# A change to a kernel

A Trainium2 kernel in raw Bass. Each change is traced through the code before it is run; then its result is given, and at the end why.

## The inputs

From the reference program:

~~~python
kernel_name = 'mk_audio_tower_d1_tok_audfeat256_r4_a5d4a3'
~~~

The reference program's inputs, by name, type and shape:

~~~text
x: float32 [64, 750, 64]
L0_tok_A_log: float32 [3, 64, 64]
L0_tok_D: float32 [3, 64]
L0_tok_W_dbc: float32 [3, 129, 64]
L0_tok_W_dt: float32 [3, 64, 1]
L0_tok_b_dt: float32 [3, 64]
L0_attn_W1: float32 [128, 64]
L0_attn_b1: float32 [128]
L0_attn_W_ih: float32 [192, 128]
L0_attn_b_ih: float32 [192]
L0_attn_W_hh: float32 [192, 64]
L0_attn_b_hh: float32 [192]
L0_ffn_router_w: float32 [8, 64]
L0_ffn_w1: float32 [8, 64, 64]
L0_ffn_b1: float32 [8, 64]
L0_ffn_w2: float32 [8, 64, 64]
L0_ffn_b2: float32 [8, 64]
~~~

## The kernel

This version passes the check below. Parts that the changes do not touch are left out, as marked.

~~~python
import concourse.bass as bass
from concourse import mybir
from contextlib import ExitStack
FP32 = mybir.dt.float32
BF16 = mybir.dt.bfloat16
ALU = mybir.AluOpType
ACT = mybir.ActivationFunctionType
HALF = 64
PAIRS = 32
T = 5
COLS = T * PAIRS
SEQ = [750, 375, 187]
CHUNKS = [-(-s // T) for s in SEQ]
FIRST = [0, CHUNKS[0], CHUNKS[0] + CHUNKS[1]]
TOTAL = sum(CHUNKS)
# ... lines 16 to 26 stand in the diff
    ctx = ExitStack()
    with ctx:
        def sb(name, shape, dt=FP32):
            return ctx.enter_context(nc.sbuf_tensor(name, shape, dt))
        def ps(name, shape):
# ... lines 32 to 56 stand in the diff
        sel = sb("sel", [128, 128], BF16)
# ... lines 58 to 72 stand in the diff
            for l in range(3):
                a, b = FIRST[l] + 2, FIRST[l] + CHUNKS[l] - 4
                if l == 2:
                    b -= 1
                n = (b - a + 1) // 3
                out.append(("loop", a, n))
                nxt = FIRST[l + 1] + 2 if l < 2 else TOTAL + 2
                out += [("one", p) for p in range(a + 3 * n, nxt)]
            return out
# ... lines 82 to 90 left out
                    _, a, n = item
                    with eng.Fori(0, n) as i:
                        turn[0] = i
                        for j in range(3):
                            period(i * 3 + (a + j), (a + j) % 3, layers(a + j), a + j)
        def wait(eng, s, value, least):
            if least > 0:
                eng.wait_ge(s, value)
        def snap(eng, v):
# ... lines 100 to 123 stand in the diff
                wait(sp, S["s_dd"], used, c0 - 2)
                sp.dma_start(xin[k][:], xT[bass.ds(at_c, 1), :, :].rearrange("c p n -> (c p) n")).then_inc(s_xt[k], 16)
            def load_y(c, c0, l):
                n, n0 = c - FIRST[l], c0 - FIRST[l]
                chunks = min(2, CHUNKS[l - 1] - 2 * n0)
                at_row, at_x = snap(sp, n * (2 * COLS)), snap(sp, n * 2)
                stored = snap(sp, (n * 2 + (FIRST[l - 1] + chunks)) * 80)
                x_stored = snap(sp, (n * 2 + chunks) * 16)
                used = snap(sp, c - FIRST[1])
                wait(sp, S["s_xs"], used, c0 - FIRST[1])
                sp.wait_ge(s_y[0], stored)
                sp.wait_ge(s_y[1], stored)
                if l == 2:
                    sp.wait_ge(S["s_x1s"], x_stored)
                rows = y_dram[l - 1].rearrange("t p f -> (t p) f")
                sp.dma_start(yld[:, 0:chunks * YT // 2, :],
                             rows[bass.ds(at_row, chunks * COLS), :].rearrange("(i r) f -> r i f", r=YROWS)).then_inc(S["s_yl"], 16)
                sp.dma_start(xprev[:, 0:chunks, :],
                             x_dram[l - 1][bass.ds(at_x, chunks), :, :].rearrange("c p n -> p c n")).then_inc(S["s_xp"], 16)
            def store_x(c, c0, l):
                at_c, there = snap(sp, c - FIRST[l]), snap(sp, c - (FIRST[1] - 1))
                sp.wait_ge(S["s_xin"], there)
                sp.dma_start(x_dram[l][bass.ds(at_c, 1), :, :].rearrange("c p n -> (c p) n"), xin[c0 % 3][:]).then_inc(S["s_x1s"], 16)
# ... lines 147 to 164 stand in the diff
                l = ls[3]
                if ls[4] == 0:
                    load_x(p + 3, p0 + 3, (p0 + 3) % 3)
                if ls[4]:
                    load_y(p + 3, p0 + 3, ls[4])
                if l is not None and l > 0:
                    store_x(c, c0, l)
                if l is not None:
# ... lines 173 to 199 stand in the diff
                        wait(pool, S["s_h"], p * SLOTS + (s - 1), p0 * SLOTS + s - 1)
                        nc.gpsimd.tensor_tensor(now, now, before, ALU.mult).then_inc(S["s_u"], 1)
# ... lines 202 to 215 stand in the diff
                for s in range(SLOTS):
                    t, es = s // 2, slice(32 * (s % 2), 32 * (s % 2) + 32)
                    if ls[1] is not None:
                        n = p * SLOTS + (s + 1)
                        dve.wait_ge(S["s_dxb"], n)
                        if s == 0:
# ... lines 222 to 237 stand in the diff
                        pairs = xprev[:].rearrange("p v (t n) -> p (v t) n", t=T)
                        nc.vector.tensor_tensor(xin[k][:].rearrange("p (t n) -> p t n", t=T), pairs[:, 0:2 * T:2, :], pairs[:, 1:2 * T:2, :],
# ... lines 240 to 342 stand in the diff
                            if s < SLOTS - 1 and ls[1] is not None:
                                dx_broadcast(p, p0, k, s + 1)
# ... lines 345 to 401 stand in the diff
GC = SEQ[2] // GS
GN = GS * PAIRS
NTOK = SEQ[2] * PAIRS
GROUP = 512
NG = -(-NTOK // GROUP)
TOK = NG * GROUP
TILES = GROUP // 128
PIECE_AT = (0, 2, 4, 6, 8, 9)
PIECES = len(PIECE_AT)
SEQS = 2 * PAIRS
E8 = 8
EPS = 1e-5
def tail(nc, io):
    ctx = ExitStack()
    with ctx:
        def sb(name, shape, dt=FP32):
            return ctx.enter_context(nc.sbuf_tensor(name, shape, dt))
        def ps(name, shape):
            return ctx.enter_context(nc.psum_tensor(name, shape, FP32))
        def sem(name):
            return ctx.enter_context(nc.semaphore(name))
        hT = sb("hT", [128, TOK])
        xT = sb("xnT", [128, TOK])
# ... lines 425 to 436 left out
        zt = sb("gzt", [HALF, SEQS])
# ... lines 438 to 446 left out
        ident = sb("tident", [128, 128])
        ones = sb("ones64", [128, 128])
        dsk = sb("tdsk", [128, 3])
# ... lines 450 to 458 left out
        NT = NG * TILES * 2
# ... lines 460 to 465 left out
        r3 = sb("r3v", [128, NT])
        he = [sb(f"he{k}", [128, 4, GROUP]) for k in range(2)]
        pd = [sb(f"pd{k}", [128, E8, HALF]) for k in range(2)]
        rd = [sb(f"rd{k}", [128, HALF]) for k in range(2)]
        ob = [sb(f"ob{k}", [128, TILES, 128]) for k in range(2)]
        bank = [ps(f"bank{k}", [128, 512]) for k in range(8)]
        names = ("t_c t_z t_w t_y0 t_y1 t_tr t_h t_mean t_xc t_sq t_var t_sd t_rs t_xn t_h1 t_gel t_gxm t_gx t_pg t_pn t_rz t_gz t_rh t_rn t_nt t_hc t_b3 t_br "
                 "t_nb t_hs t_h4 t2_mean t2_xc t2_sq t2_var t2_sd t2_rs t2_xn t_rt t_cp t_lg t_q t_ex t_e1 t_eg t_ps t_pm t_rd t_ob t_o0 t_o1").split()
# ... lines 474 to 480 stand in the diff
                body(1, 1, 1)
                start = 2
            with eng.Fori(start // 2, n // 2) as j:
                for u in range(2):
                    body(j * 2 + u, u, start + u)
            if n % 2:
                body(n - 1, 0, n - 1)
        def skewed(eng, n, first, second):
            first(0, 0, 0)
            def both(i, k, i0):
# ... lines 491 to 494 left out
        def wait(eng, s, value, least):
            if least > 0:
                eng.wait_ge(S[s], value)
        def cols(i, n=GROUP, off=0):
            return bass.ds(i * n + off, n)
        @block.sync
        def _(sp):
            n = 0
            def load(dst, src):
                nonlocal n
                n += 1
                sp.dma_start(dst, src).then_inc(S["t_c"], 16)
            for b in range(2):
# ... lines 508 to 514 stand in the diff
            load(b1[:], io["b1"])
            load(wih[:], io["WihT"])
            load(ident[:], io["ident"])
            load(ones[:], io["ones64"])
            load(eb1[:], io["eb1"])
# ... lines 520 to 526 stand in the diff
                load(ew2[h, :, h], io["ew2"][b])
                load(w1t[h, b, :], io["W1T"])
                load(rw[h, b, :], io["rwT"])
                load(ew1[h, b, :, :], io["ew1"])
            assert n == NLOAD, n
            sp.wait_ge(S["t_b3"], 5)
            sp.dma_start(eb2r[:], eb2p[:]).then_inc(S["t_br"], 16)
            def load_y(i, k, i0, rows=GROUP):
                at, used = (i * GROUP, i - 1) if isinstance(i, int) else (sp.snap(i * GROUP), sp.snap(i - 1))
                wait(sp, "t_tr", used, i0 - 1)
                full = rows // 128
                sp.dma_start(yl[k][:, 0:full, :], yrows[bass.ds(at, full * 128), :].rearrange("(k r) f -> r k f", r=128)).then_inc(S[f"t_y{k}"], 16)
# ... lines 539 to 545 left out
            def out(i, k, i0):
                at = i * GROUP if isinstance(i, int) else sp.snap(i * GROUP)
                done = (i + 1) * (2 * TILES) if isinstance(i, int) else sp.snap((i + 1) * (2 * TILES))
                sp.wait_ge(S["t_ob"], done)
                sp.dma_start(io["out"][bass.ds(at, GROUP), :].rearrange("(k r) f -> r k f", r=128), ob[k][:]).then_inc(S[f"t_o{k}"], 16)
# ... lines 551 to 555 left out
        def _(pool):
# ... lines 557 to 560 left out
            nc.gpsimd.memset(hT[:, CHUNKS[2] * COLS:TOK], 0.0).then_inc(S["t_z"], 1)
            nc.gpsimd.memset(eps[:], EPS).then_inc(S["t_z"], 1)
            def add_state(i, k, i0):
                pool.wait_ge(S["t_hc"], i * 2 + 2)
                nc.gpsimd.tensor_tensor(hT[:, cols(i, GN)], hx[:].rearrange("p s n -> p (s n)"), hT[:, cols(i, GN)], ALU.add).then_inc(S["t_h4"], 1)
            run2(pool, GC, add_state)
            def copy(i, k, i0):
                pool.wait_ge(S["t2_xn"], i + 1)
                wait(pool, "t_ps", (i - 1) * 8, i0 - 1)
                nc.gpsimd.tensor_tensor(hcp[k][:], hT[:, cols(i)], xT[:, cols(i)], ALU.add).then_inc(S["t_cp"], 1)
            run2(pool, NG, copy)
        @block.vector
        def _(dve):
            dve.wait_ge(S["t_c"], NC_)
            dve.wait_ge(S["t_z"], 6)
            nc.vector.tensor_scalar(whh[:, 0:128], whh[:, 0:128], 0.5, None, ALU.mult).then_inc(S["t_w"], 1)
            nc.vector.tensor_scalar(whh[:, 128:192], whh[:, 128:192], 0.25, None, ALU.mult).then_inc(S["t_w"], 1)
            nc.vector.tensor_tensor(brz[:, 0:1], brz[:, 0:1], brz[:, 1:2], ALU.add).then_inc(S["t_w"], 1)
            nc.vector.tensor_scalar(bn[:, 1:2], bn[:, 1:2], 0.5, None, ALU.mult).then_inc(S["t_w"], 1)
            for v in range(3):
                nc.vector.tensor_copy(eb2p[:, v, :], eb2[:]).then_inc(S["t_b3"], 1)
                if v < 2:
                    dve.wait_ge(S["t_b3"], 2 * v + 1)
                    nc.vector.tensor_tensor(eb2[:], eb2[:], eb2p[:, v, :], ALU.subtract).then_inc(S["t_b3"], 1)
                    dve.wait_ge(S["t_b3"], 2 * v + 2)
            dve.wait_ge(S["t_w"], 4)
            nc.vector.tensor_copy(cn[:], bn[:, 1:2].broadcast_to([HALF, SEQS])).then_inc(S["t_w"], 1)
            nc.vector.memset(hs[1][:, GS - 1, :], 0.0).then_inc(S["t_w"], 1)
            def skip(i, k, i0):
                dve.wait_ge(S["t_tr"], i + 1)
                nc.vector.scalar_tensor_tensor(hT[:, cols(i)], hT[:, cols(i)], dsk[:, 2:3], bank[k][:],
                                               ALU.mult, ALU.add).then_inc(S["t_h"], 1)
            def center(pre):
                def body(i, k, i0):
                    dve.wait_ge(S[pre + "_mean"], i + 1)
                    nc.vector.tensor_tensor(xT[:, cols(i)], hT[:, cols(i)], bank[2 + k][:], ALU.subtract).then_inc(S[pre + "_xc"], 1)
                return body
            def scale(pre):
                def body(i, k, i0):
# ... lines 600 to 602 left out
                    nc.vector.tensor_tensor(xT[:, cols(i)], xT[:, cols(i)], sd[k][:], ALU.mult).then_inc(S[pre + "_xn"], 1)
# ... lines 604 to 615 left out
            def gru(i, k, i0):
                for s in range(GS):
                    m = i * GS + s
                    n_ps = bank[6 + (s + k) % 2][0:HALF, 0:SEQS]
                    before = hs[k][:, s - 1, :] if s else hs[1 - k][:, GS - 1, :]
                    dve.wait_ge(S["t_rz"], m + 1)
                    dve.wait_ge(S["t_pn"], m + 1)
                    nc.vector.scalar_tensor_tensor(nt[:], rt[:], 1.0, n_ps, ALU.add, ALU.mult).then_inc(S["t_rh"], 1)
                    dve.wait_ge(S["t_rh"], m + 1)
                    nc.vector.tensor_tensor(nt[:], nt[:], gn[k][:, s, :], ALU.add).then_inc(S["t_rn"], 1)
                    wait(dve, "t_hs", m, i0 * GS + s)
                    dve.wait_ge(S["t_gz"], m + 1)
                    nc.vector.scalar_tensor_tensor(za[:], zt[:], 1.0, before, ALU.add, ALU.mult).then_inc(S["t_q"], 1)
                    dve.wait_ge(S["t_nt"], m + 1)
                    nc.vector.scalar_tensor_tensor(nb[:], zt[:], 1.0, nt[:], ALU.subtract, ALU.mult).then_inc(S["t_nb"], 1)
                    dve.wait_ge(S["t_nb"], m + 1)
                    dve.wait_ge(S["t_q"], m + 1)
                    if s == 0:
                        wait(dve, "t_hc", (i - 1) * 2, (i0 - 1) * 2)
                    nc.vector.scalar_tensor_tensor(hs[k][:, s, :], za[:], 0.5, nb[:], ALU.mult, ALU.subtract).then_inc(S["t_hs"], 1)
# ... lines 636 to 652 left out
            nc.vector.tensor_tensor(pr[:], lg[:], bc(r1), ALU.subtract).then_inc(S["t_lg"], 1)
# ... lines 654 to 693 left out
        def _(act):
# ... lines 695 to 708 left out
            def norm(pre):
                square(pre)(0, 0, 0)
                def both(i, k, i0):
# ... lines 712 to 718 left out
            def gates(i, k, i0, piece):
# ... lines 720 to 723 left out
                else:
# ... lines 725 to 727 left out
                    rows, out, bias = (128, grz[k], brz) if piece < 4 else (HALF, gn[k], bn)
# ... lines 729 to 757 left out
            def experts(i, k, i0):
                for b in range(2):
                    for m in range(4):
# ... lines 761 to 764 left out
                        nc.scalar.activation(he[b][:, m, :], bank[m % 2][:], ACT.Gelu, bias=eb1[:, m:m + 1]).then_inc(S["t_eg"], 1)
            run2(act, NG, experts)
        @block.tensor
        def _(pe):
            pe.wait_ge(S["t_c"], NC_)
            pe.wait_ge(S["t_z"], 6)
            def transpose_y(i, k, i0):
                pe.wait_ge(S[f"t_y{k}"], (i - k) * 8 + (32 if i0 == NG - 1 else 16))
                wait(pe, "t_h", i - 1, i0 - 1)
                for t in range(TILES):
                    last = nc.tensor.transpose(bank[k][:, t * 128:(t + 1) * 128], yl[k][:, t, :], ident[:])
                last.then_inc(S["t_tr"], 1)
            def mean(pre, i, k, i0):
                if pre == "t":
                    pe.wait_ge(S["t_h"], i + 1)
                wait(pe, pre + "_xc", i - 1, i0 - 1)
                nc.tensor.matmul(bank[2 + k][:], ones[:], hT[:, cols(i)], start=True, stop=True).then_inc(S[pre + "_mean"], 1)
            def var(pre, i, k, i0):
                pe.wait_ge(S[pre + "_sq"], i + 1)
                wait(pe, pre + "_sd", i - 1, i0 - 1)
# ... lines 785 to 796 left out
            def both(i, k, i0):
# ... lines 798 to 806 left out
            def inputs(i, k, i0, piece):
                if piece < 2:
                    wait(pe, "t_gel", i * 2, i0 * 2)
                    nc.tensor.matmul(bank[piece][:, 0:GN], w1t[:, piece, :], xT[:, cols(i, GN)], start=True, stop=True).then_inc(S["t_h1"], 1)
                else:
                    if piece == 2:
                        pe.wait_ge(S["t_gel"], i * 2 + 2)
                    before = (-1, 0, 1, 2)[piece - 2]
                    wait(pe, "t_gx", i * 4 + before, i0 * 4 + before)
                    g, b = slice(0, 128) if piece < 4 else slice(128, 192), piece % 2
                    last = nc.tensor.matmul(bank[4 + b][0:128 if piece < 4 else HALF, 0:GN], wih[:, g], hg[b][:], start=True, stop=True)
                    last.then_inc(S["t_gxm"], 1)
            for piece in range(PIECES):
                inputs(0, 0, 0, piece)
            def gru(i, k, i0, more=True):
                for s in range(GS):
# ... lines 823 to 825 left out
                    before = hs[k][:, s - 1, :] if s else hs[1 - k][:, GS - 1, :]
                    if s == 0:
                        pe.wait_ge(S["t_gx"], i * 4 + 4)
                    wait(pe, "t_gz", m - 1, m0 - 1)
                    wait(pe, "t_rh", m - 1, m0 - 1)
                    nc.tensor.matmul(g_ps, ident[:], grz[k][:, s, :], start=True, stop=False)
                    nc.tensor.matmul(n_ps, ident[0:HALF, 0:HALF], cn[:], start=True, stop=False)
                    wait(pe, "t_hs", m, m0)
                    nc.tensor.matmul(g_ps, whh[:, 0:128], before, start=False, stop=True).then_inc(S["t_pg"], 1)
                    nc.tensor.matmul(n_ps, whh[:, 128:192], before, start=False, stop=True).then_inc(S["t_pn"], 1)
# ... lines 836 to 843 left out
            for n in range(NT // 2):
                last = nc.tensor.matmul(bank[4 + n // (NT // 4)][:, n % (NT // 4) * 2 * E8:(n % (NT // 4) + 1) * 2 * E8], xT[:, n * 128:(n + 1) * 128],
                                        rw[:].rearrange("p b e -> p (b e)"), start=True, stop=True)
            last.then_inc(S["t_rt"], 1)
            def up(i, b, m, i0):
                n, n0 = i * 8 + (b * 4 + m), i0 * 8 + b * 4 + m
                wait(pe, "t_eg", n - 1, n0 - 1)
                nc.tensor.matmul(bank[m % 2][:], ew1[:, b, m, :], xT[:, cols(i)], start=True, stop=True).then_inc(S["t_e1"], 1)
            def down_one(i, k, b, j, i0):
# ... lines 853 to 857 left out
                wait(pe, "t_ob", n - 1, n0 - 1)
# ... lines 859 to 862 left out
                for m in range(4):
                    last = nc.tensor.matmul(bank[4 + v][:, m * 128:(m + 1) * 128], he[b][:, m, j * 128:(j + 1) * 128], ew2[:, m, :], start=False, stop=(m == 3))
                last.then_inc(S["t_ps"], 1)
# ... lines 866 to 879 left out
def program(nc, io):
    io["y2"] = nc.dram_tensor("y2", [CHUNKS[2] * T, PAIRS, 128], FP32, kind="Internal").ap()
    io["x2"] = nc.dram_tensor("x2", [CHUNKS[2], 128, COLS], FP32, kind="Internal").ap()
    ssm(nc, io)
    tail(nc, io)
def kernel(**inputs):
    import numpy as np
    import ml_dtypes
    import concourse.bacc as bacc
    from concourse.bass_utils import run_bass_kernel_spmd
    inp = {k: np.asarray(v) for k, v in inputs.items()}
    c0 = CHUNKS[0]
# ... lines 892 to 912 stand in the diff
        "WihT": lay(inp["L0_attn_W_ih"].T),
        "bih": lay(inp["L0_attn_b_ih"].reshape(3, HALF, 1)),
        "WhhT": lay(inp["L0_attn_W_hh"].T),
        "bhh": lay(inp["L0_attn_b_hh"].reshape(3, HALF, 1)),
        "ones64": mean,
        "ew1": lay(inp["L0_ffn_w1"].transpose(1, 0, 2).reshape(HALF, 4, 128)),
        "eb1": lay(inp["L0_ffn_b1"].reshape(4, 128).T),
        "ew2": lay(inp["L0_ffn_w2"].reshape(4, 2, HALF, HALF).transpose(1, 2, 0, 3)),
# ... lines 921 to 923 left out
        "down": np.tile(np.arange(8, 0, -1, dtype=f), (128, 1)),
    }
    nc = bacc.Bacc("TRN2", target_bir_lowering=False, num_devices=1)
    io = {k: nc.dram_tensor(k + "_in", a.shape, mybir.dt.from_np(a.dtype), kind="ExternalInput").ap() for k, a in arrays.items()}
    io["out"] = nc.dram_tensor("out", (TOK, 128), FP32, kind="ExternalOutput").ap()
# ... lines 929 to 932 left out
~~~

## The check

Each version is built for the chip and then run in the instruction-level simulator with its race detector on. The run must end, and the outputs must be finite and agree with the reference within bounds. A version can fail by a data race, a semaphore race, a deadlock, NaN or inf, wrong values, a read of memory that it has not written, or a refusal by the build. The simulator fills memory that was never written with NaN and refuses most reads of bytes that still belong to an earlier tile. The race detector takes semaphore waits and drains, with what follows from them, as order. Queue order serves between TensorE's matmuls and transposes, except in the row-tile case below; on another engine it does not order a compute instruction's write after an earlier compute instruction's read, whatever the distance. It also counts as data races, when nothing orders them, two engines on one PSUM bank and 32-partition quadrant, reads included; two matmuls from different row tiles of one tiling mode into one bank and quadrant; and two Pool instructions in which different Q7 cores both read or both write the same 16 partitions, the cores being counted from each operand's start partition. A wait on an engine's compute instruction covers its earlier compute instructions. Most reads of SBUF or PSUM bytes last written under another tensor's name are refused, padding included.

## Change 1, to the kernel above

~~~diff
--- before.py
+++ after.py
@@ -16,11 +16,16 @@
 SLOTS = 2 * T
 YROWS = 80
 YT = 2 * COLS // YROWS
-STEPS = HALF // 2
-SPARE = slice(2 * COLS, 3 * COLS)
-Z_STEP, B_STEP, C_STEP, P0_STEP, P1_STEP, TR_STEP = 2, 3, 1, 13, 17, 30
-DX_STEPS = (0, 4, 7, 10, 13, 17, 20, 23, 26, 29)
-Y_STEPS = (5, 12, 19, 26)
+GROUPS = [(q, (0, 3, 6, 9, 12, 14)[m], (3, 3, 3, 3, 2, 2)[m]) for m in range(6) for q in range(4)]
+STEPS = len(GROUPS)
+LIMB9 = range(9)
+YG = 4
+C_STEP, Z_STEP, TR_STEP = 0, 2, 23
+CZ_STEP, ZA_STEP, ZL_STEP, P0_STEP, P1_STEP = 1, 3, 4, 10, 14
+DX_STEPS = (0, 2, 4, 7, 9, 11, 14, 16, 18, 21)
+Y_STEPS = (1, 3, 6, 8, 12, 14, 17, 19)
+EV_STEPS = (5, 10, 16, 21)
+DL_SLOT, R1_SLOT, P2_SLOT = 2, 4, 5
 def layer_of(g):
     return 2 if g >= FIRST[2] else 1 if g >= FIRST[1] else 0
 def ssm(nc, io):
@@ -32,25 +37,25 @@
             return ctx.enter_context(nc.psum_tensor(name, shape, FP32))
         def sem(name):
             return ctx.enter_context(nc.semaphore(name))
-        xT, AlogT, Dp, WT, Wr, Wdt, bdt, sel_d, id_d = (io[k] for k in ("xT", "AlogT", "D", "WT", "Wr", "Wdt", "bdt", "sel", "ident"))
+        xT, Alog, Dp, Wbd, Wdt, bdt, sel_d, id_d = (io[k] for k in ("xT", "Alog", "D", "Wbd", "Wdt", "bdt", "sel", "ident"))
         y_dram = [nc.dram_tensor(f"y{i}", [CHUNKS[i] * T, PAIRS, 128], FP32, kind="Internal").ap() for i in range(2)]
         y_dram.append(io["y2"])
         x_dram = [xT, nc.dram_tensor("x1", [CHUNKS[1], 128, COLS], FP32, kind="Internal").ap(), io["x2"]]
-        hb = [sb(f"h{k}", [128, HALF, T, PAIRS]) for k in range(3)]
+        hb = [sb(f"h{k}", [128, T, PAIRS, HALF]) for k in range(3)]
         row = [sb(f"row{k}", [128, 16, 2, COLS], BF16) for k in range(3)]
-        cz = [sb(f"cz{k}", [128, PAIRS, 32]) for k in range(3)]
+        al = sb("al", [128, 3, 16, 128], BF16)
+        cz = [sb(f"cz{k}", [128, PAIRS // 2, 2, 48]) for k in range(3)]
         xin = [sb(f"xin{k}", [128, COLS]) for k in range(3)]
         bt = [sb(f"bt{k}", [128, COLS]) for k in range(3)]
         zt = sb("zt", [128, COLS])
         rz = sb("rz", [128, COLS])
-        dd = sb("dd", [128, 2, COLS])
-        d3 = sb("d3", [128, 3, 2, COLS], BF16)
-        ysb = sb("ysb", [128, 8, T * HALF])
+        d3 = sb("d3", [128, 3, 2 * COLS], BF16)
+        ysb = sb("ysb", [128, YG, T * HALF])
         yld = sb("yld", [YROWS, YT, 128])
         xprev = sb("xprev", [128, 2, COLS])
-        wbd = sb("wbd", [128, 3, 3, 128])
-        wr = sb("wr", [128, 3])
-        at = sb("at", [128, 3, HALF])
+        wbd = sb("wbd", [128, 9, 128])
+        at = sb("at", [HALF, 3 * HALF])
+        as3 = sb("as3", [HALF, 3, 3, HALF], BF16)
         dsk = sb("dsk", [128, 3])
         wdt = sb("wdt", [128, 3])
         bd = sb("bd", [128, 3])
@@ -58,15 +63,20 @@
         ident = sb("ident", [128, 128])
         psX = ps("psX", [128, 2, 32, PAIRS])
         psD = [ps(f"psD{k}", [128, 512]) for k in range(2)]
-        psC = [ps(f"psC{k}", [128, 512]) for k in range(2)]
+        psC = ps("psC", [128, 512])
+        psS = ps("psS", [128, 512])
+        zone, bone, cone = slice(0, COLS), slice(COLS, 2 * COLS), slice(2 * COLS, 3 * COLS)
+        both = slice(0, 2 * COLS)
         S = {n: sem(n) for n in (
-            "s_const s_wz s_wd s_wrep s_ea s_at s_xt0 s_xt1 s_xt2 s_yl s_xp s_tr s_xo s_xs s_xin s_x1s s_rb s_za s_rz s_zl s_bt s_dl s_dd s_p0 "
-            "s_r1 s_bb s_p1 s_p2 s_row0 s_row1 s_row2 s_cp s_cz s_db s_exp s_dxb s_m s_u s_h s_c s_ev s_y0 s_y1 s_psz").split()}
+            "s_const s_w0 s_ea s_at s_as s_al s_xt0 s_xt1 s_xt2 s_yl s_xp s_tr s_xo s_xs s_xin s_x1s s_zb s_za s_rz s_zl s_bt s_dl s_dd s_p0 "
+            "s_r1 s_p1 s_p2 s_row0 s_row1 s_row2 s_cp s_cz s_db s_exp s_dxb s_m s_u s_h s_c s_ev s_y0 s_y1").split()}
         s_row = [S["s_row0"], S["s_row1"], S["s_row2"]]
         s_xt = [S["s_xt0"], S["s_xt1"], S["s_xt2"]]
         s_y = [S["s_y0"], S["s_y1"]]
         block = ctx.enter_context(nc.Block())
-        N_CONST = 10
+        NCONST = 7 * 16
+        ZEROED = 7
+        ROWS = 9 * 16
         turn = [0]
         def plan():
             out = [("one", p) for p in (-3, -2, -1, 0, 1)]
@@ -100,24 +110,19 @@
             return v if isinstance(v, int) else eng.snap(v)
         def thirds(c, c0):
             return turn[0] + (c0 // 3 + 1)
-        def y_step(i):
-            return Y_STEPS[i // 8]
         @block.sync
         def _(sp):
-            for b in range(2):
-                h = slice(b * 64, b * 64 + 64)
-                sp.dma_start(at[h, :, :], AlogT.rearrange("l n e -> n l e")).then_inc(S["s_const"], 16)
-                sp.dma_start(wr[h, :], Wr).then_inc(S["s_const"], 16)
-                sp.dma_start(dsk[h, :], Dp).then_inc(S["s_const"], 16)
-                sp.dma_start(wdt[h, :], Wdt).then_inc(S["s_const"], 16)
-                sp.dma_start(bd[h, :], bdt).then_inc(S["s_const"], 16)
+            sp.dma_start(at[:], Alog.rearrange("e l n -> e (l n)")).then_inc(S["s_const"], 16)
+            sp.dma_start(wbd[:], Wbd).then_inc(S["s_const"], 16)
+            sp.dma_start(dsk[:], Dp).then_inc(S["s_const"], 16)
+            sp.dma_start(wdt[:], Wdt).then_inc(S["s_const"], 16)
+            sp.dma_start(bd[:], bdt).then_inc(S["s_const"], 16)
             sp.dma_start(sel[:], sel_d).then_inc(S["s_const"], 16)
             sp.dma_start(ident[:], id_d).then_inc(S["s_const"], 16)
-            sp.wait_ge(S["s_wz"], 1)
-            for b in range(2):
-                h = slice(b * 64, b * 64 + 64)
-                for l in range(3):
-                    sp.dma_start(wbd[h, l, 1:3, h], WT[l, :, 1:129].rearrange("k (v n) -> k v n", v=2)).then_inc(S["s_wd"], 16)
+            def limbs_of_A(l):
+                for c in LIMB9:
+                    for b in range(2):
+                        sp.dma_start(al[16 * b + c:128:32, l, :, 64 * b:64 * b + 64], as3[:, l, c % 3, :]).then_inc(S["s_al"], 16)
             def load_x(c, c0, k):
                 at_c, used = snap(sp, c), snap(sp, c - 2)
                 wait(sp, S["s_cp"], used, c0 - 2)
@@ -147,18 +152,23 @@
             def rows_out(c, c0):
                 k = c0 % 3
                 sp.wait_ge(S["s_p2"], c + 1)
-                for b in range(2):
-                    for s in range(3):
-                        sp.dma_start(row[k][3 * b + s:128:32, :, :, :],
-                                     d3[b * 64:b * 64 + 64, s, :, :]).then_inc(s_row[k], 16)
+                for r in LIMB9:
+                    if r % 3 == 0:
+                        sp.dma_start(row[k][r:128:16, :, :, :], d3[:, r // 3, :]).then_inc(s_row[k], 16)
+                    else:
+                        sp.dma_start(row[k][r:128:16, :, 0, :], d3[:, r // 3, zone]).then_inc(s_row[k], 16)
             def store_y(c, c0, half, l):
-                at_t, there = [snap(sp, (c - FIRST[l]) * T + t) for t in range(T)], snap(sp, c * 8 + (4 * half + 4))
+                at_t, there = [snap(sp, (c - FIRST[l]) * T + t) for t in range(T)], snap(sp, c * YG + (2 * half + 2))
                 sp.wait_ge(S["s_ev"], there)
                 for t in range(T):
                     dst = y_dram[l][bass.ds(at_t[t], 1), 16 * half:16 * half + 16, :]
-                    sp.dma_start(dst.rearrange("t (g j) (b e) -> (j t b) g e", j=4, b=2),
-                                 ysb[t:128:16, 4 * half:4 * half + 4, t * HALF:(t + 1) * HALF]).then_inc(s_y[half], 16)
+                    sp.dma_start(dst.rearrange("t (g j h) (b e) -> (t j h b) g e", j=4, h=2, b=2),
+                                 ysb[t:128:8, 2 * half:2 * half + 2, t * HALF:(t + 1) * HALF]).then_inc(s_y[half], 16)
             def period(p, k, ls, p0):
+                if p0 == -3:
+                    sp.wait_ge(S["s_w0"], ZEROED)
+                    sp.wait_ge(S["s_as"], 5)
+                    limbs_of_A(0)
                 if 2 <= p0:
                     store_y(p - 2, p0 - 2, 1, layer_of(p0 - 2))
                 c, c0 = p + 2, p0 + 2
@@ -173,27 +183,33 @@
                     rows_out(c, c0)
                 if ls[0] is not None:
                     store_y(p - 1, p0 - 1, 0, ls[0])
+                if p0 == 0:
+                    limbs_of_A(1)
+                    limbs_of_A(2)
             run(sp, period)
             for h in range(2):
                 sp.wait_ge(s_y[h], 80 * TOTAL)
             sp.wait_ge(S["s_x1s"], 16 * (CHUNKS[1] + CHUNKS[2]))
         @block.gpsimd
         def _(pool):
-            nc.gpsimd.memset(wbd[:], 0.0).then_inc(S["s_wz"], 1)
+            nc.gpsimd.memset(al[:], 0.0).then_inc(S["s_w0"], 1)
             for k in range(3):
-                nc.gpsimd.memset(cz[k][:], 0.0).then_inc(S["s_psz"], 1)
+                nc.gpsimd.memset(row[k][:], 0.0).then_inc(S["s_w0"], 1)
+            for k in range(3):
+                nc.gpsimd.memset(cz[k][:], 0.0).then_inc(S["s_w0"], 1)
             def period(p, k, ls, p0):
                 l = ls[1]
                 if l is None:
                     return
                 for s in range(SLOTS):
                     t, es = s // 2, slice(32 * (s % 2), 32 * (s % 2) + 32)
-                    now = hb[k][:, es, t, :]
+                    now = hb[k][:, t, :, es]
                     if t == 0:
-                        pool.wait_ge(S["s_exp"], p * 64 + 32 * (s + 1))
-                        before = hb[(k + 2) % 3][:, es, T - 1, :]
+                        before = hb[(k + 2) % 3][:, T - 1, :, es]
                     else:
-                        before = hb[k][:, es, t - 1, :]
+                        before = hb[k][:, t - 1, :, es]
+                    if s == 0:
+                        pool.wait_ge(S["s_exp"], p * STEPS + STEPS)
                     if t == 0 and p0 in FIRST:
                         nc.gpsimd.memset(now, 0.0).then_inc(S["s_u"], 1)
                     else:
@@ -202,14 +218,19 @@
             run(pool, period)
         @block.vector
         def _(dve):
-            dve.wait_ge(S["s_const"], 16 * 12)
-            dve.wait_ge(S["s_wz"], 1)
-            for b in range(2):
-                h = slice(b * 64, b * 64 + 64)
-                for l in range(3):
-                    nc.vector.tensor_copy(wbd[h, l, 0, h], wr[h, l:l + 1].broadcast_to([64, 64])).then_inc(S["s_wrep"], 1)
             dve.wait_ge(S["s_ea"], 1)
             nc.vector.tensor_scalar(at[:], at[:], -1.0, None, ALU.mult).then_inc(S["s_at"], 1)
+            dve.wait_ge(S["s_at"], 1)
+            atv = at[:].rearrange("e (l n) -> e l n", l=3)
+            nc.vector.tensor_copy(as3[:, :, 0, :], atv).then_inc(S["s_as"], 1)
+            dve.wait_ge(S["s_as"], 1)
+            nc.vector.tensor_tensor(atv, atv, as3[:, :, 0, :], ALU.subtract).then_inc(S["s_as"], 1)
+            dve.wait_ge(S["s_as"], 2)
+            nc.vector.tensor_copy(as3[:, :, 1, :], atv).then_inc(S["s_as"], 1)
+            dve.wait_ge(S["s_as"], 3)
+            nc.vector.tensor_tensor(atv, atv, as3[:, :, 1, :], ALU.subtract).then_inc(S["s_as"], 1)
+            dve.wait_ge(S["s_as"], 4)
+            nc.vector.tensor_copy(as3[:, :, 2, :], atv).then_inc(S["s_as"], 1)
             def period(p, k, ls, p0):
                 c, c0, l2 = p + 2, p0 + 2, ls[3]
                 kx = c0 % 3
@@ -222,16 +243,16 @@
                             dve.wait_ge(S["s_bt"], p + 1)
                         b_t = bt[k][:, t * PAIRS:(t + 1) * PAIRS].unsqueeze(1).broadcast_to([128, 32, PAIRS])
                         nc.vector.tensor_tensor(psX[:, s % 2], psX[:, s % 2], b_t, ALU.mult).then_inc(S["s_m"], 1)
-                        now = hb[k][:, es, t, :]
+                        now = hb[k][:, t, :, es]
                         dve.wait_ge(S["s_m"], n)
                         dve.wait_ge(S["s_u"], n)
-                        nc.vector.tensor_tensor(now, now, psX[:, s % 2], ALU.add).then_inc(S["s_h"], 1)
-                    if s == 9 and ls[4]:
+                        nc.vector.tensor_tensor(now, now, psX[:, s % 2].rearrange("p e n -> p n e"), ALU.add).then_inc(S["s_h"], 1)
+                    if s == SLOTS - 1 and ls[4]:
                         l4, n4, c4 = ls[4], p + (3 - FIRST[1]), p0 + 3 - FIRST[1]
                         dve.wait_ge(S["s_tr"], n4 + 1)
                         dve.wait_ge(S["s_xp"], (n4 + 1) * 16)
                         nc.vector.scalar_tensor_tensor(xprev[:].rearrange("p v n -> p (v n)"), xprev[:].rearrange("p v n -> p (v n)"), dsk[:, l4 - 1:l4],
-                                                       psC[0][:, 0:2 * COLS], ALU.mult, ALU.add).then_inc(S["s_xo"], 1)
+                                                       psS[:, both], ALU.mult, ALU.add).then_inc(S["s_xo"], 1)
                         dve.wait_ge(S["s_xo"], n4 + 1)
                         dve.wait_ge(S["s_cp"], p + 1)
                         wait(dve, S["s_x1s"], (n4 - 2) * 16, (c4 - 2) * 16)
@@ -240,103 +261,97 @@
                                                 ALU.add).then_inc(S["s_xs"], 1)
                     if l2 is None:
                         continue
-                    if s == 3:
+                    if s == DL_SLOT:
                         dve.wait_ge(S["s_zl"], c + 1)
                         dve.wait_ge(S["s_rz"], c + 1)
-                        wait(dve, S["s_p2"], c, c0)
-                        nc.vector.tensor_tensor(dd[:, 0, :], zt[:], rz[:], ALU.add).then_inc(S["s_dl"], 1)
+                        nc.vector.tensor_tensor(psS[:, zone], psS[:, zone], rz[:], ALU.add).then_inc(S["s_dl"], 1)
                         dve.wait_ge(S["s_dl"], c + 1)
-                        nc.vector.tensor_tensor(dd[:, 1, :], dd[:, 0, :], xin[kx][:], ALU.mult).then_inc(S["s_dd"], 1)
-                    if s == 4:
+                        dve.wait_ge(S["s_bt"], c + 1)
+                        nc.vector.tensor_tensor(psS[:, bone], psS[:, zone], xin[kx][:], ALU.mult).then_inc(S["s_dd"], 1)
+                    if s == R1_SLOT:
                         dve.wait_ge(S["s_p0"], c + 1)
-                        nc.vector.tensor_tensor(dd[:], dd[:], d3[:, 0], ALU.subtract).then_inc(S["s_r1"], 1)
-                    if s == 5:
+                        nc.vector.tensor_tensor(psS[:, both], psS[:, both], d3[:, 0], ALU.subtract).then_inc(S["s_r1"], 1)
+                    if s == P2_SLOT:
                         dve.wait_ge(S["s_p1"], c + 1)
-                        nc.vector.tensor_tensor(d3[:, 2], dd[:], d3[:, 1], ALU.subtract).then_inc(S["s_p2"], 1)
+                        nc.vector.tensor_tensor(d3[:, 2], psS[:, both], d3[:, 1], ALU.subtract).then_inc(S["s_p2"], 1)
             run(dve, period)
         @block.scalar
         def _(act):
             act.preload_act_table_set("natural_log_exp_and_others")
-            act.wait_ge(S["s_const"], 16 * 12)
+            act.wait_ge(S["s_const"], NCONST)
             nc.scalar.activation(at[:], at[:], ACT.Exp).then_inc(S["s_ea"], 1)
-            act.wait_ge(S["s_at"], 1)
             def period(p, k, ls, p0):
                 c, c0, l2 = p + 2, p0 + 2, ls[3]
                 kx = c0 % 3
                 ke = (k + 1) % 3
-                for i in range(STEPS):
+                for i, (q, j, ne) in enumerate(GROUPS):
                     if i == 0 and l2:
                         act.wait_ge(S["s_xs"], c - (FIRST[1] - 1))
                         nc.scalar.activation(xin[kx][:], xin[kx][:], ACT.Copy, scale=0.5).then_inc(S["s_xin"], 1)
                     if i == 0 and ls[2] is not None:
-                        wait(act, S["s_c"], (p - 1) * 8, (p0 - 1) * 8)
+                        wait(act, S["s_c"], (p - 1) * YG, (p0 - 1) * YG)
                         wait(act, S["s_u"], (p - 1) * SLOTS + 2, (p0 - 1) * SLOTS + 2)
-                    if i == Z_STEP and l2 is not None:
+                    if i == CZ_STEP and ls[1] is not None:
+                        act.wait_ge(S["s_cp"], p + 1)
+                        if p0 < 3:
+                            act.wait_ge(S["s_w0"], ZEROED)
+                        for b in range(2):
+                            h = slice(b * 64, b * 64 + 64)
+                            nc.scalar.activation(cz[k][h, :, :, 8 * b:8 * b + T], psS[h, cone].rearrange("p (t m h) -> p m h t", t=T, h=2),
+                                                 ACT.Copy).then_inc(S["s_cz"], 1)
+                    if i == ZA_STEP and l2 is not None:
+                        act.wait_ge(S["s_zb"], c + 1)
                         wait(act, S["s_dl"], c, c0)
-                        act.wait_ge(S["s_rb"], c + 1)
-                        z = psD[i % 2][:, SPARE]
+                        z = psS[:, zone]
                         nc.scalar.activation(zt[:], z, ACT.Abs, bias=bd[:, l2:l2 + 1], scale=wdt[:, l2:l2 + 1]).then_inc(S["s_za"], 1)
                         nc.scalar.activation(rz[:], z, ACT.Relu, bias=bd[:, l2:l2 + 1], scale=wdt[:, l2:l2 + 1]).then_inc(S["s_rz"], 1)
-                    if i == B_STEP and l2 is not None:
+                        wait(act, S["s_m"], (c - 2) * SLOTS, (c0 - 2) * SLOTS)
+                        nc.scalar.activation(bt[kx][:], psS[:, bone], ACT.Copy).then_inc(S["s_bt"], 1)
                         act.wait_ge(S["s_za"], c * 2 + 1)
                         nc.scalar.activation(zt[:], zt[:], ACT.Exp, scale=-1.0).then_inc(S["s_za"], 1)
-                        act.wait_ge(S["s_bb"], c + 1)
-                        wait(act, S["s_m"], (c - 2) * SLOTS, (c0 - 2) * SLOTS)
-                        nc.scalar.activation(bt[kx][:], psD[i % 2][:, SPARE], ACT.Copy).then_inc(S["s_bt"], 1)
-                    if i == B_STEP + 1 and l2 is not None:
+                    if i == ZL_STEP and l2 is not None:
                         act.wait_ge(S["s_za"], c * 2 + 2)
-                        nc.scalar.activation(zt[:], zt[:], ACT.Ln, bias=1.0).then_inc(S["s_zl"], 1)
-                    if i == C_STEP and ls[1] is not None:
-                        act.wait_ge(S["s_cp"], p + 1)
-                        for b in range(2):
-                            h = slice(b * 64, b * 64 + 64)
-                            nc.scalar.activation(cz[k][h, :, 16 * b:16 * b + T], psD[i % 2][h, SPARE].rearrange("p (t n) -> p n t", t=T),
-                                                 ACT.Copy).then_inc(S["s_cz"], 1)
+                        act.wait_ge(S["s_rz"], c + 1)
+                        nc.scalar.activation(psS[:, zone], zt[:], ACT.Ln, bias=1.0).then_inc(S["s_zl"], 1)
                     if i == P0_STEP and l2 is not None:
                         act.wait_ge(S["s_dd"], c + 1)
                         if c0 > 0:
-                            act.wait_ge(s_row[(c0 - 1) % 3], thirds(c - 1, c0 - 1) * 96)
-                        nc.scalar.activation(d3[:, 0], dd[:], ACT.Copy).then_inc(S["s_p0"], 1)
+                            act.wait_ge(s_row[(c0 - 1) % 3], thirds(c - 1, c0 - 1) * ROWS)
+                        nc.scalar.activation(d3[:, 0], psS[:, both], ACT.Copy).then_inc(S["s_p0"], 1)
                     if i == P1_STEP and l2 is not None:
                         act.wait_ge(S["s_r1"], c + 1)
-                        nc.scalar.activation(d3[:, 1], dd[:], ACT.Copy).then_inc(S["s_p1"], 1)
+                        nc.scalar.activation(d3[:, 1], psS[:, both], ACT.Copy).then_inc(S["s_p1"], 1)
+                    if ls[0] is not None and i in EV_STEPS:
+                        evac(p - 1, p0 - 1, EV_STEPS.index(i))
                     if ls[2] is not None:
                         act.wait_ge(S["s_db"], (p + 1) * STEPS + (i + 1))
-                        for e in (2 * i, 2 * i + 1):
-                            nc.scalar.activation(hb[ke][:, e], psD[i % 2][:, (e % 2) * COLS:(e % 2 + 1) * COLS].rearrange("p (t n) -> p t n", t=T),
-                                                 ACT.Exp, scale=at[:, ls[2], e:e + 1]).then_inc(S["s_exp"], 1)
-                    for g in range(8):
-                        if ls[0] is not None and i == y_step(4 * g + 3) + 1:
-                            evac(p - 1, p0 - 1, g)
+                        e0 = 16 * q + j
+                        nc.scalar.activation(hb[ke][:, :, :, e0:e0 + ne].rearrange("p t n e -> p e t n"),
+                                             psD[i % 2][:, 0:ne * COLS].rearrange("p (e t n) -> p e t n", e=ne, t=T),
+                                             ACT.Exp).then_inc(S["s_exp"], 1)
             def evac(c, c0, g):
-                act.wait_ge(S["s_c"], c * 8 + (g + 1))
-                if g % 4 == 0:
-                    wait(act, s_y[g // 4], c * 80, c0)
-                nc.scalar.activation(ysb[:, g, :], psC[g % 2][:, 0:T * HALF], ACT.Copy).then_inc(S["s_ev"], 1)
+                act.wait_ge(S["s_c"], c * YG + (g + 1))
+                if g % 2 == 0:
+                    wait(act, s_y[g // 2], c * 80, c0)
+                nc.scalar.activation(ysb[:, g, :], psC[:, 0:T * HALF], ACT.Copy).then_inc(S["s_ev"], 1)
             run(act, period)
         @block.tensor
         def _(pe):
-            pe.wait_ge(S["s_const"], 16 * 12)
-            pe.wait_ge(S["s_wd"], 16 * 6)
-            pe.wait_ge(S["s_wrep"], 6)
-            pe.wait_ge(S["s_psz"], 3)
+            pe.wait_ge(S["s_const"], NCONST)
+            pe.wait_ge(S["s_w0"], ZEROED)
             def dx_broadcast(c, c0, k, s):
                 t = s // 2
                 wait(pe, S["s_h"], c * SLOTS + (s - 1), c0 * SLOTS + s - 1)
-                for q in (0, 1):
-                    e4 = 2 * (s % 2) + q
-                    r = slice(32 * e4, 32 * e4 + 6)
-                    last = nc.tensor.matmul(psX[:, s % 2, 16 * q:16 * q + 16, :], sel[r, :], row[k][r, :, 1, t * PAIRS:(t + 1) * PAIRS],
+                for v in (0, 1):
+                    q = 2 * (s % 2) + v
+                    r = slice(32 * q, 32 * q + 32)
+                    last = nc.tensor.matmul(psX[:, s % 2, 16 * v:16 * v + 16, :], sel[r, :], row[k][r, :, 1, t * PAIRS:(t + 1) * PAIRS],
                                             start=True, stop=True)
                 last.then_inc(S["s_dxb"], 1)
             def period(p, k, ls, p0):
                 c, c0, l2 = p + 2, p0 + 2, ls[3]
                 kx = c0 % 3
                 ke = (k + 1) % 3
-                if p0 == -1:
-                    pe.wait_ge(S["s_rz"], 1)
-                    pe.wait_ge(S["s_za"], 1)
-                    pe.wait_ge(S["s_bt"], 1)
                 for i in range(STEPS):
                     for s in range(SLOTS):
                         if i == DX_STEPS[s]:
@@ -345,57 +360,58 @@
                             if s == SLOTS - 1 and ls[2] is not None:
                                 dx_broadcast(p + 1, p0 + 1, ke, 0)
                     if ls[2] is not None:
-                        if i == Z_STEP + 2 and l2 is not None:
-                            pe.wait_ge(S["s_rz"], c + 1)
-                            pe.wait_ge(S["s_za"], c * 2 + 1)
-                        if i == B_STEP + 2 and l2 is not None:
-                            pe.wait_ge(S["s_bt"], c + 1)
-                        if i == C_STEP + 2 and ls[1] is not None:
+                        delta_broadcast(p + 1, p0 + 1, ke, i, ls[2])
+                    if i == C_STEP and ls[1] is not None:
+                        wait(pe, S["s_p2"], min_chunk(p + 2, p0 + 2), p0 + 2)
+                        if ls[3]:
+                            pe.wait_ge(S["s_xo"], c - (FIRST[1] - 1))
+                        nc.tensor.matmul(psS[:, cone], wbd[:, 3 * ls[1] + 2, :], xin[k][:], start=True, stop=True).then_inc(S["s_cp"], 1)
+                    if i == Z_STEP and l2 is not None:
+                        if ls[1] is not None:
                             pe.wait_ge(S["s_cz"], p * 2 + 2)
-                        delta_broadcast(p + 1, p0 + 1, ke, i)
-                    if i == Z_STEP and l2 is not None:
+                        wait(pe, S["s_p2"], c, c0)
                         if l2 == 0:
                             pe.wait_ge(s_xt[kx], thirds(c, c0) * 16)
                         else:
                             pe.wait_ge(S["s_xin"], c - (FIRST[1] - 1))
-                        nc.tensor.matmul(psD[i % 2][:, SPARE], wbd[:, l2, 0, :], xin[kx][:], start=True, stop=True).then_inc(S["s_rb"], 1)
-                    if i == B_STEP and l2 is not None:
-                        nc.tensor.matmul(psD[i % 2][:, SPARE], wbd[:, l2, 1, :], xin[kx][:], start=True, stop=True).then_inc(S["s_bb"], 1)
-                    if i == C_STEP and ls[1] is not None:
-                        if ls[2] is None:
-                            pe.wait_ge(S["s_exp"], (p + 1) * HALF)
-                        nc.tensor.matmul(psD[i % 2][:, SPARE], wbd[:, ls[1], 2, :], xin[k][:], start=True, stop=True).then_inc(S["s_cp"], 1)
+                        nc.tensor.matmul(psS[:, zone], wbd[:, 3 * l2, :], xin[kx][:], start=True, stop=True)
+                        nc.tensor.matmul(psS[:, bone], wbd[:, 3 * l2 + 1, :], xin[kx][:], start=True, stop=True).then_inc(S["s_zb"], 1)
                     if i == TR_STEP and ls[4]:
                         n4 = p + (3 - FIRST[1])
                         pe.wait_ge(S["s_yl"], (n4 + 1) * 16)
-                        pe.wait_ge(S["s_ev"], (p - 1) * 8 + 7)
+                        wait(pe, S["s_p2"], min_chunk(p + 3, p0 + 3), p0 + 3)
                         for j in range(YT):
-                            last = nc.tensor.transpose(psC[0][:, j * YROWS:(j + 1) * YROWS], yld[:, j, :], ident[0:YROWS, 0:YROWS])
+                            last = nc.tensor.transpose(psS[:, j * YROWS:(j + 1) * YROWS], yld[:, j, :].rearrange("r (b q e) -> r q b e", b=2, q=4),
+                                                       ident[0:YROWS, 0:YROWS])
                         last.then_inc(S["s_tr"], 1)
-                    if ls[0] is not None:
-                        for j in range(PAIRS):
-                            if y_step(j) == i:
-                                y_matmul(p - 1, p0 - 1, (k + 2) % 3, j)
-            def delta_broadcast(c, c0, k, ep):
-                if ep == 0:
-                    pe.wait_ge(s_row[k], thirds(c, c0) * 96)
-                if c0 > 0 or ep >= 2:
-                    pe.wait_ge(S["s_exp"], c * 64 + 2 * (ep - 1))
-                r = slice(32 * (ep // 8), 32 * (ep // 8) + 6)
-                nc.tensor.matmul(psD[ep % 2][:, 0:2 * COLS], sel[r, :], row[k][r, 2 * (ep % 8):2 * (ep % 8) + 2, 0, :],
-                                 start=True, stop=True).then_inc(S["s_db"], 1)
-            def y_matmul(c, c0, k, i):
-                g, j = i // 4, i % 4
+                    if ls[0] is not None and i in Y_STEPS:
+                        y_matmul(p - 1, p0 - 1, (k + 2) % 3, Y_STEPS.index(i))
+            def min_chunk(v, v0):
+                return v if v0 <= TOTAL else TOTAL
+            def delta_broadcast(c, c0, k, i, l):
+                q, j, ne = GROUPS[i]
                 if i == 0:
+                    pe.wait_ge(s_row[k], thirds(c, c0) * ROWS)
+                    if c0 in FIRST:
+                        pe.wait_ge(S["s_al"], 18 * 16 * (l + 1))
+                if c0 > 0 or i >= 2:
+                    pe.wait_ge(S["s_exp"], c * STEPS + (i - 1))
+                r = slice(32 * q, 32 * q + 32)
+                for v in range(ne):
+                    last = nc.tensor.matmul(psD[i % 2][:, v * COLS:(v + 1) * COLS], al[r, l, j + v, :], row[k][r, j + v, 0, :], start=True, stop=True)
+                last.then_inc(S["s_db"], 1)
+            def y_matmul(c, c0, k, n):
+                g, h = n // 2, n % 2
+                if n == 0:
                     pe.wait_ge(S["s_h"], (c + 1) * SLOTS)
                     pe.wait_ge(S["s_cz"], (c + 1) * 2)
-                if i == 0 and FIRST[1] - 3 <= c0 < TOTAL - 3:
-                    pe.wait_ge(S["s_xo"], c + (4 - FIRST[1]))
-                if j == 0 and (c0 > 0 or g >= 2):
-                    pe.wait_ge(S["s_ev"], c * 8 + (g - 1))
-                last = nc.tensor.matmul(psC[g % 2][32 * j:32 * j + 32, 0:T * HALF], cz[k][:, i, :], hb[k][:, :, :, i].rearrange("p e t -> p t e"),
-                                        start=True, stop=True)
-                if j == 3:
+                if h == 0:
+                    wait(pe, S["s_ev"], c * YG + g, c0 * YG + g)
+                czv = cz[k][:].rearrange("p m h x -> p m (h x)")
+                for j in range(4):
+                    last = nc.tensor.matmul(psC[32 * j:32 * j + 32, 0:T * HALF], czv[:, 4 * g + j, 32 * h:32 * h + 32], hb[k][:, :, 8 * g + 2 * j + h, :],
+                                            start=(h == 0), stop=(h == 1))
+                if h == 1:
                     last.then_inc(S["s_c"], 1)
             run(pe, period)
 GS = 11
@@ -474,7 +490,7 @@
         S = {n: sem(n) for n in names}
         yrows = io["y2"].rearrange("t p f -> (t p) f")
         block = ctx.enter_context(nc.Block())
-        NLOAD = 26
+        NLOAD = 33
         def run2(eng, n, body, start=0):
             if start == 0:
                 body(0, 0, 0)
@@ -508,7 +524,7 @@
                 h = slice(64 * b, 64 * b + 64)
                 load(brz[h, 0:1], io["bih"][b])
                 load(brz[h, 1:2], io["bhh"][b])
-                load(dsk[h, :], io["D"])
+                load(dsk[h, :], io["Dt"])
             load(bn[:, 0:1], io["bih"][2])
             load(bn[:, 1:2], io["bhh"][2])
             load(whh[:], io["WhhT"])
@@ -520,7 +536,10 @@
             load(eb2[:], io["eb2"])
             load(one3[:], io["one3"])
             load(down[:], io["down"])
-            load(hT[:, 0:CHUNKS[2] * COLS].rearrange("p (c n) -> p c n", n=COLS), io["x2"].rearrange("c p n -> p c n"))
+            for b in range(2):
+                for q in range(4):
+                    load(hT[64 * b + 16 * q:64 * b + 16 * q + 16, 0:CHUNKS[2] * COLS].rearrange("p (c n) -> p c n", n=COLS),
+                         io["x2"][:, 32 * q + 16 * b:32 * q + 16 * b + 16, :].rearrange("c p n -> p c n"))
             sp.wait_ge(S["t_z"], 6)
             for b in range(2):
                 h = slice(64 * b, 64 * b + 64)
@@ -892,21 +911,28 @@
     f = np.float32
     def lay(a):
         return np.ascontiguousarray(a)
-    sel = np.zeros((128, 128), ml_dtypes.bfloat16)
-    for q in range(4):
-        for b in range(2):
-            sel[32 * q + 3 * b:32 * q + 3 * b + 3, 64 * b:64 * b + 64] = 1
+    def by_quarter(a):
+        return lay(np.broadcast_to(a.reshape(4, 1, 16, -1), (4, 2, 16, a.size // HALF)).reshape(128, -1))
+    sel = np.zeros((4, 2, 16, 2, HALF), ml_dtypes.bfloat16)
+    for b in range(2):
+        sel[:, b, (0, 3, 6), b] = 1
+    wdbc = inp["L0_tok_W_dbc"]
+    wbd = np.zeros((4, 2, 16, 3, 3, 128), f)
+    for b in range(2):
+        wbd[:, b, :, :, 0].reshape(4, 16, 3, 4, 2, 16)[:, :, :, :, b, :] = wdbc[:, 0, :].T.reshape(4, 16, 3, 1, 1)
+        for v in range(2):
+            wbd[:, b, :, :, 1 + v, HALF * b:HALF * b + HALF] = wdbc[:, 1 + 64 * v:65 + 64 * v, :].transpose(2, 0, 1).reshape(4, 16, 3, HALF)
     mean = np.zeros((128, 128), f)
     mean[0:64, 0:64] = mean[64:128, 64:128] = 1.0 / HALF
     arrays = {
-        "xT": lay(inp["x"].reshape(2, PAIRS, c0, T, HALF).transpose(2, 0, 4, 3, 1).reshape(c0, 128, COLS)),
-        "AlogT": lay(inp["L0_tok_A_log"].transpose(0, 2, 1)),
-        "D": lay(inp["L0_tok_D"].T),
-        "Wr": lay(inp["L0_tok_W_dbc"][:, 0, :].T),
-        "WT": lay(inp["L0_tok_W_dbc"].transpose(0, 2, 1)),
-        "Wdt": lay(inp["L0_tok_W_dt"][:, :, 0].T),
-        "bdt": lay(inp["L0_tok_b_dt"].T),
-        "sel": sel,
+        "xT": lay(inp["x"].reshape(2, PAIRS, c0, T, 4, 16).transpose(2, 4, 0, 5, 3, 1).reshape(c0, 128, COLS)),
+        "Alog": lay(inp["L0_tok_A_log"].transpose(1, 0, 2)),
+        "D": by_quarter(lay(inp["L0_tok_D"].T)),
+        "Dt": lay(inp["L0_tok_D"].T),
+        "Wbd": wbd.reshape(128, 9, 128),
+        "Wdt": by_quarter(lay(inp["L0_tok_W_dt"][:, :, 0].T)),
+        "bdt": by_quarter(lay(inp["L0_tok_b_dt"].T)),
+        "sel": sel.reshape(128, 128),
         "ident": np.eye(128, dtype=f),
         "W1T": lay(inp["L0_attn_W1"].T),
         "b1": lay(inp["L0_attn_b1"][:, None]),
~~~

### Trace

1. Hunks in order.
 - Constants: 24 GROUPS, new step tables.
 - Buffers: `hb` becomes [128,T,PAIRS,HALF]; new `al`, `as3`; `cz` widened; `wbd` is [128,9,128]; `dd` removed; `psC` is one bank and `psS` is new.
 - SP: constant loads, `limbs_of_A`, nine `rows_out` DMAs, `store_y` by h and b.
 - Pool: memsets counted on `s_w0`. DVE: three limbs of A, delta arithmetic in `psS`.
 - ACT: reads and writes `psS`, grouped Exp. PE: C, Z, transpose and y retargeted.
 - Tail and host: `Dt`, eight `x2` loads, NLOAD, new layouts.

2. Space. PSUM: `psX` is 2·32·32·4 = 8 KiB, 4 banks; `psD` 2, `psC` 1, `psS` 1, total 8. SBUF bytes: hb 122880, row 30720, al 12288, cz 18432, xin and bt 3840, zt and rz 1280, d3 1920, ysb 5120, yld 2048, xprev 1280, wbd 4608, at and as3 1920, sel and ident 768, three small ones 36. The sum is 207140, below about 212,800, so small padding still fits.

3. Startup counts. Seven constant DMAs match `NCONST = 7 * 16`. Memsets 1+3+3 match `ZEROED = 7`. SP waits for that and for `s_as` 5 before filling `al`, and PE waits for it before reading row padding. ACT waits for it when `p0 < 3`, before writing `cz`. The limb chain on DVE has a wait at each dependence, 1 through 4. `dsk` on DVE is first read after PE's constant wait. Loads in the tail: 26 − 1 + 8 = 33.

4. Do the values line up? `al` partition 32q+16b+c carries limb c%3 of A, and row partition 16(2q+b)+r carries limb r//3 of delta; nine products give the full product. Slot 1 is filled only at r = 0, 3, 6, exactly where `sel` is 1; the rest is zero. `wbd` column block 0 replicates delta's input in (q,b,e) order, blocks 1 and 2 give (b,n). The numpy reshape only splits the last axis, so the assignment lands in a view.

5. y path. For h=0, `czv` columns 0..31 hold C at 8b+t and zeros above 15. For h=1, flat 32..63 starts at h0 x=32 (zero), so h1 x=0 lands at column 16. Output partition is 32j+16h+8b+t, and `ysb[t:128:8]` enumerates (j h b), as the destination does. `start=(h == 0)` clears only its own bank × quadrant, which the Trainium skill's PSUM page gives as the zero region; the four j are four quadrants. The indices agree.

6. Row tiles. Within one group `psD[i%2]` receives one q; the next group in that bank waits for `s_exp` of its predecessor. In `psX`, bank 2(s%2)+v always has the same q. Neither bank sees two row tiles at once.

7. Is `psS` shared unsafely? Period p: C waits `s_p2` ≥ p+2, then `s_xo` when ls[3]. ACT reads cone after `s_cp`; Z waits `s_cz` 2p+2. ACT Abs, Relu and Copy follow `s_zb`; Ln writes zone after `s_rz`. DVE adds after `s_zl`, writes bone after `s_bt`. Then dd, p0, r1, p1, p2 alternate by semaphores. The transpose at step 23 waits `s_p2` ≥ p+3; DVE reads after `s_tr`. Each handover is waited.

8. Last trips: at p = TOTAL−2 there is no Z, so who orders C of TOTAL−1 after ACT's cone read? delta_broadcast at i = 3 waits for exp index 1, which ACT issues after the cz copies at i = 1; a wait on an engine's compute instruction covers its earlier compute instructions. At p = TOTAL−1, `min_chunk` caps the value at TOTAL, so no impossible wait arises.

9. Deadlock. DVE stops at slot 2 for ACT step 4, slot 4 for step 10, slot 5 for step 14. PE step 9 needs slot 3, and ACT step 4 needs only PE step 2 plus earlier groups. PE step 14 needs slot 5's add, which precedes the p1 wait. PE step 16 needs slot 6, behind ACT 14, which needs PE 13. EV steps 5, 10, 16, 21 follow y pairs ending at 3, 8, 14, 19; y at 6, 12, 17 needs the previous evacuation. No cycle appears.

10. Reuse. `hb[ke]` is rewritten after `s_c` (p−1)·4 and `s_u` (p−1)·10+2, covering chunk p−2's y and its two last-step readers. Pool's slot 0 waits all 24 exps. `d3` waits 144 on the previous row's semaphore, equal to nine DMAs. `row[k]` is refilled after `s_p2` of c, which follows PE's Z in period p, later than every read of chunk c−3.

11. Can `s_al` be met by different increments? For l=0, SP issues the others after `rows_out(2)` waits `s_p2` ≥ 3, which follows PE's wait. For l=1, `wait_ge(S["s_al"], 576)` stands while 864 may be on the way, all issued on SP. The Trainium skill says DMA completions on one issuer are not FIFO, so in principle the later eighteen can help fill the count.

12. Checked against unchanged code: DVE's `s_x1s` wait of (n4−2)·16 stands with the store of n4−1 possibly in flight on SP. That version passes, which suggests the detector accepts same-queue counts, though it does not prove it. At chunk 150 the transfers issued in period 0 should long be complete, so values would be right. This remains the one open risk.

13. Operands: each DVE instruction has one PSUM input, ACT and DVE write fp32 to PSUM, Pool touches none. The transpose takes `r q b e`, three free dims of 128 elements; rearranged operands with several free dims are already used in matmuls.

14. Forecast: layouts, bank handovers and counts close. The riskiest new access is PE's C write to `psS` cone, closed by `s_p2` with `s_cz` or the exp waits. The remaining doubt is the shared `s_al` count, a possible semaphore race; a pass is more likely.

Verdict before the run: it passes the check (chance of passing: 66 in 100).

### Result

The version was refused by the build.

~~~text
AssertionError: matmul: the stationary operand (lhsT) lowers to [[512, 80], [16, 4], [64, 2], [1, 16]], which must be a [K, M] pattern with exactly one free dimension (got 4 dims including the partition dim); slice or rearrange lhsT so its free dims merge (the compiler back end: "RHS AP can only have one free dimension")
  line 338, in ssm: @block.tensor
  line 416, in _: run(pe, period)
  line 99, in run: period(p, p % 3, layers(p), p)
  line 384, in period: last = nc.tensor.transpose(psS[:, j * YROWS:(j + 1) * YROWS], yld[:, j, :].rearrange("r (b q e) -> r q b e", b=2, q=4),
~~~

## Trying a fix

The message refuses the transpose of `yld[:, j, :]`. Its stationary operand has [512, 80] for the partitions, YT·128 = 512 elements per row and YROWS = 80 rows, then three free dims, 4·2·16 = 128 columns. Change 1 set this off with `.rearrange("r (b q e) -> r q b e", b=2, q=4)`: stepping q by 16 and b by 64 cannot merge, and only one free dimension is allowed. The output must still arrive in q, b, e order to match `xprev`. A repair can therefore reorder `yld` before PE reads it. Slicing the transpose by q and b would need output starts such as 16, off the 32-partition grid. `load_y` can place the 16-column blocks instead: eight DMAs, 8·16 = 128 increments per load. The other printed stationary operands keep one free dim.

~~~diff
--- before.py
+++ after.py
@@ -142,6 +142,9 @@
                     sp.wait_ge(S["s_x1s"], x_stored)
                 rows = y_dram[l - 1].rearrange("t p f -> (t p) f")
-                sp.dma_start(yld[:, 0:chunks * YT // 2, :],
-                             rows[bass.ds(at_row, chunks * COLS), :].rearrange("(i r) f -> r i f", r=YROWS)).then_inc(S["s_yl"], 16)
+                for b in range(2):
+                    for q in range(4):
+                        to, fr = 32 * q + 16 * b, 64 * b + 16 * q
+                        sp.dma_start(yld[:, 0:chunks * YT // 2, to:to + 16],
+                                     rows[bass.ds(at_row, chunks * COLS), fr:fr + 16].rearrange("(i r) f -> r i f", r=YROWS)).then_inc(S["s_yl"], 16)
                 sp.dma_start(xprev[:, 0:chunks, :],
                              x_dram[l - 1][bass.ds(at_x, chunks), :, :].rearrange("c p n -> p c n")).then_inc(S["s_xp"], 16)
@@ -379,9 +382,8 @@
                     if i == TR_STEP and ls[4]:
                         n4 = p + (3 - FIRST[1])
-                        pe.wait_ge(S["s_yl"], (n4 + 1) * 16)
+                        pe.wait_ge(S["s_yl"], (n4 + 1) * 128)
                         wait(pe, S["s_p2"], min_chunk(p + 3, p0 + 3), p0 + 3)
                         for j in range(YT):
-                            last = nc.tensor.transpose(psS[:, j * YROWS:(j + 1) * YROWS], yld[:, j, :].rearrange("r (b q e) -> r q b e", b=2, q=4),
-                                                       ident[0:YROWS, 0:YROWS])
+                            last = nc.tensor.transpose(psS[:, j * YROWS:(j + 1) * YROWS], yld[:, j, :], ident[0:YROWS, 0:YROWS])
                         last.then_inc(S["s_tr"], 1)
                     if ls[0] is not None and i in Y_STEPS:
~~~

The stationary operand becomes 128 adjacent columns, and source column 64b+16q+e lands at 32q+16b+e. Each DMA keeps three dims. The wait counts all eight, and the next load follows `s_xs`, hence the transpose. The last value, 113·128 = 14464, is below the 21040 of `s_y`. No memory is added. What remains is a later fault the build hid, chiefly the shared `s_al` count of 576 with 864 under way; a pass is somewhat more likely. Chance of passing: 57 in 100.

The patched version failed with a semaphore race.

~~~text
SemaphoreRace: PE (I-9892) waits for semaphore $105 s_al >= 576, which can be met by SP (I-115) (incremented it to 304), SP (I-116) (incremented it to 320), SP (I-117) (incremented it to 336), SP (I-118) (incremented it to 352), SP (I-119) (incremented it to 368), SP (I-120) (incremented it to 384), SP (I-121) (incremented it to 400), SP (I-122) (incremented it to 416), SP (I-123) (incremented it to 432), SP (I-124) (incremented it to 448), SP (I-125) (incremented it to 464), SP (I-126) (incremented it to 480), SP (I-127) (incremented it to 496), SP (I-128) (incremented it to 512), SP (I-129) (incremented it to 528), SP (I-130) (incremented it to 544), SP (I-131) (incremented it to 560), SP (I-132) (incremented it to 576) and also by SP (I-133) (incremented it to 592), SP (I-134) (incremented it to 608), SP (I-135) (incremented it to 624), SP (I-136) (incremented it to 640), SP (I-137) (incremented it to 656), SP (I-138) (incremented it to 672), SP (I-139) (incremented it to 688), SP (I-140) (incremented it to 704), SP (I-141) (incremented it to 720), SP (I-142) (incremented it to 73
~~~

### A second try, on top of the first

The first cause held: the transpose now builds, and a second fault that the refusal hid shows. PE's wait for `s_al` of 576 is `18 * 16 * (l + 1)` at l = 1. SP issues `limbs_of_A(1)`, whose eighteen DMAs are listed raising the count from 304 to 576, and `limbs_of_A(2)`, beginning at 592, in period 0 with no wait between them. The later increments follow neither the PE wait nor the increments it counts, so they can fill the count early. Step 11 named this risk and step 12 left it open. A repair must make the wait count everything that may be in flight: 3·288 = 864. At l = 0 the wait of 288 stays, as SP issues the rest after an `s_p2` wait that follows it. Changing the wait needs no further semaphore.

~~~diff
--- before.py
+++ after.py
@@ -396,5 +396,5 @@
                     pe.wait_ge(s_row[k], thirds(c, c0) * ROWS)
                     if c0 in FIRST:
-                        pe.wait_ge(S["s_al"], 18 * 16 * (l + 1))
+                        pe.wait_ge(S["s_al"], 18 * 16 * (3 if l else 1))
                 if c0 > 0 or i >= 2:
                     pe.wait_ge(S["s_exp"], c * STEPS + (i - 1))
~~~

With 864 required, all 54 DMAs into `al` must be complete and no increment is left to stand in for another, at l = 1 and at l = 2 alike. SP issues them all in period 0, long before chunk 150, and needs nothing from that wait, so no cycle arises. The eight `yld` loads and the values for layers 1 and 2 are still unproved by a finished run. A pass is likelier than not. Chance of passing: 74 in 100.

The patched version passed the check.

The run confirms both repairs together, the eight `yld` loads and the 864 wait, in the check; the version was not run on a chip. The patch cures both faults. It gives up the single `yld` DMA per load, and layer 1 now also waits for layer 2's limbs. The second try's "A repair must make the wait count everything that may be in flight" is too strict: a semaphore for each layer's limbs, or a wait that orders the later batch, would also meet the rule. Its "SP issues them all in period 0" is false: `limbs_of_A(0)` stands at `p0 == -3`, so 36 of the 54 go out in period 0.

## Why change 1 failed

A stationary operand may have one free dimension only, which is the message's rule, and `transpose` puts its data operand in that place. Before the change `yld[:, j, :]` was a plain slice of adjacent columns.

The second fault has another rule. A wait for at least a count is safe from an increment that it does not count if that increment is ordered after the wait, or after the increments counted. The kernel before the change had no `s_al`.

On a chip. The build refuses this version, so no program exists and nothing reaches a chip.

The trace in hindsight. Step 13 went wrong: "three free dims of 128 elements; rearranged operands with several free dims are already used in matmuls." It treated the two matmul operands alike. The multi-dimensional pattern in the old kernel, `hb[k][:, :, :, i].rearrange("p e t -> p t e")`, is the moving operand. Printed stationary operands such as `sel[r, :]`, `wbd[:, l2, 0, :]`, `cz[k][:, i, :]` and the removed `yld[:, j, :]` each have one free dimension. In the new code `czv` was reshaped with `(h x)` so that its slice is one too. That contrast pointed at the new operand. Step 12's "This remains the one open risk" was therefore false too.

The suspicion about `s_al` in step 11 was right, though the build stopped before it could show. Step 12's appeal to the passing kernel's `s_x1s` wait did not carry over. Its remark that the transfers "should long be complete" rests on time, which the detector does not take as order.

To carry over. When a change puts a rearranged view into a matmul or transpose, find which operand is stationary and check from the steps that its free dimensions merge into one; a multi-dimensional moving operand elsewhere is no precedent. When several batches of DMAs share a semaphore, see that each increment that a wait does not count is ordered after the wait or after the increments it counts. Otherwise count that batch too, order it, or give it its own semaphore.
